# A change to a kernel

A Trainium2 kernel in raw Bass. Each change is traced through the code before it is run; then its result is given, and at the end why.

## The inputs

From the reference program:

~~~python
kernel_name = 'mk_decoder_preln_d1_seqx_r4_7399e6'
~~~

The reference program's inputs, by name, type and shape:

~~~text
x: float32 [4, 512, 1024]
ctx_1024: float32 [4, 1601, 256]
mask_SxS2_ff0: float32 [512, 1601]
L0_attn_wq: float32 [1024, 1024]
L0_attn_wk: float32 [1024, 1024]
L0_attn_wv: float32 [1024, 1024]
L0_attn_wo: float32 [1024, 1024]
L0_ffn_Wq: float32 [64, 1024]
L0_ffn_Wr: float32 [48, 64]
L0_ffn_aux_keys: float32 [256, 64]
L0_ffn_aux_values: float32 [256, 1024]
L0_ffn_Wvd: float32 [64, 1024]
L0_ffn_Wvu: float32 [1024, 64]
L0_ffn_Wu1: float32 [256, 1024]
L0_ffn_bu1: float32 [256]
L0_ffn_Wu2: float32 [1, 256]
L0_ffn_bu2: float32 [1]
L0_ffn_gate_w1: float32 []
L0_ffn_gate_bias: float32 []
L0_ffn_log_rel: float32 [256]
~~~

## The kernel

This version passes the check below. Parts that the changes do not touch are left out, as marked.

~~~python
from contextlib import ExitStack
import concourse.bass as bass
from concourse import mybir
from concourse.alu_op_type import AluOpType as ALU
F32 = mybir.dt.float32
F32R = mybir.dt.float32r
ACT = mybir.ActivationFunctionType
AX = mybir.AxisListType
P = 128
B, S, C = 4, 512, 1024
H, D = 32, 32
G = 8
R = H // G
# ... lines 14 to 16 left out
CC = C // P
KEYS = 1601
KP = 1608
KC = (KP + P - 1) // P
KLAST = KP - (KC - 1) * P
KQ = KP // 4
# ... lines 23 to 33 left out
class Kit:
# ... lines 35 to 38 left out
    def ps(self, name, shape, dt=F32):
        return self.ctx.enter_context(self.nc.psum_tensor(f"{self.name}_{name}", shape, dt))
def semaphores(nc, keep, stage, names):
    return [keep.enter_context(nc.semaphore(f"{stage}_{n}")) for n in names.split()]
def stage_a(nc, keep, passed, x, wqkvT, rope, ident_d, qk_hi, qk_lo, v_dram):
    HT = NT // 2
# ... lines 45 to 75 left out
    with k.ctx:
# ... lines 77 to 96 left out
        Tx = k.ps("Tx", [P, CC, P])
        T = k.ps("T", [P, 2, 4, P])
        M = k.ps("M", [P, 4, 512])
        block = k.ctx.enter_context(nc.Block())
        @block.sync
        def _(sp):
# ... lines 103 to 113 left out
            def store(J, t):
                h, j = J // NJ, J % NJ
                b = h * 2 + t // QT
                if j < NR:
                    kq, cols, r = j // 2, (j % 2) * 512, rope_tile(J, t)
                    row = (kq * B + b) * C + cols
# ... lines 120 to 175 left out
        def _(act):
# ... lines 177 to 188 left out
            def shi(r):
                act.wait_ge(rt_ready, r + 1)
                wait(act, st_out[r % 2], r // 2 * 32)
                nc.scalar.activation(st_hi[:, r % 2, :, :], T[:, r % 2, :, :], ACT.Copy).then_inc(shi_ready, 1)
# ... lines 193 to 195 left out
            for J, t in SLOTS:
# ... lines 197 to 199 left out
                before = behind(J, t)
                if before:
                    shi(before[2])
# ... lines 203 to 207 left out
        def _(dve):
# ... lines 209 to 229 left out
            def xlo(u):
                dve.wait_ge(xhi_ready, u + 1)
                cols = slice((u % HT) * P, (u % HT + 1) * P)
                nc.vector.tensor_tensor(out=XL[:, :, cols], in0=Tx[:, :, :], in1=XH[:, :, cols].bitcast(F32),
# ... lines 234 to 247 left out
            def slo(r):
# ... lines 249 to 251 left out
                nc.vector.tensor_tensor(out=st_lo[:, s, :, :], in0=T[:, s, :, :],
# ... lines 253 to 255 left out
            xlo(0)
            xlo(1)
            split_w(0)
            dve.wait_ge(const_in, 32)
            for n, (J, t) in enumerate(SLOTS):
                u = norm_in(J, t)
                if u is not None:
                    norm(u)
                r = rope_tile(J, t)
                dve.wait_ge(mm_done, n + 1)
                if r is not None:
                    rotate(J, t, r)
                else:
                    v = tiles_before(J, t, False)
                    wait(dve, v_out[v % 2], v // 2 * 16)
                    nc.vector.tensor_copy(vst[:, v % 2, :], M[:, n % 4, :]).then_inc(v_ready, 1)
                if u is not None:
                    xlo(u)
                before = behind(J, t)
                if before:
                    slo(before[2])
                if J == 0 and t == 2:
                    split_w(1)
                if t == HT - 1 and J + 2 < STEPS:
                    split_w(J + 2)
        @block.tensor
        def _(pe):
            def rows_t(u):
                pe.wait_ge(xn_ready, u + 1)
                wait(pe, xlo_ready, u)
                for c in range(CC):
                    last = nc.tensor.transpose(Tx[:, c, :], xn[:, u % 2, c * P:(c + 1) * P], ident[:, :])
                last.then_inc(xt_ready, 1)
            def heads_t(r):
                pe.wait_ge(roped, r + 1)
                wait(pe, slo_ready, r - 1)
                for c in range(4):
                    last = nc.tensor.transpose(T[:, r % 2, c, :], qr[:, r % 2, c * P:(c + 1) * P], ident[:, :])
                last.then_inc(rt_ready, 1)
            def project(J, t):
                n = J * HT + t
                pe.wait_ge(xhi_ready, J // NJ * HT + t + 1)
                pe.wait_ge(xlo_ready, J // NJ * HT + t + 1)
                if n >= 4:
                    j, m = SLOTS[n - 4]
                    if rope_tile(j, m) is not None:
                        pe.wait_ge(ab_ready, rope_tile(j, m) + 1)
                    else:
                        pe.wait_ge(v_ready, tiles_before(j, m, False) + 1)
                for c in range(CC):
                    if t == 0 and c % PC == 0:
                        pe.wait_ge(whi_ready, J * PARTS + c // PC + 1)
                        pe.wait_ge(wlo_ready, J * PARTS + c // PC + 1)
                    for q, (a, w) in enumerate(((XH, WH), (XL, WH), (XH, WL))):
                        last = nc.tensor.matmul(M[:, n % 4, :], a[:, c, t * P:(t + 1) * P], w[:, J % 2, c, :],
                                                start=c == 0 and q == 0, stop=c == CC - 1 and q == 2)
                last.then_inc(mm_done, 1)
            pe.wait_ge(const_in, 32)
            rows_t(0)
            rows_t(1)
            for J, t in SLOTS:
                project(J, t)
                u = norm_in(J, t)
                if u is not None:
                    rows_t(u)
                before = behind(J, t)
                if before:
                    heads_t(before[2])
def wait(eng, sem, value):
    if not isinstance(value, int) or value > 0:
        eng.wait_ge(sem, value)
def apart(eng, sem):
    eng.sem_inc(sem, 1)
def pairs(eng, body, last):
    for it in (0, 1):
        body(it, it % 2)
    with eng.Fori(1, last // 2) as i:
        for s in (0, 1):
            body(2 * i + s, s)
    for it in (last - 1, last):
# ... lines 336 to 343 stand in the diff
    VALUES_AT = {1: 0, 3: 1, 5: 2, 7: 3}
    SPREAD_AT = 11
    INVERT_AT, OUT_AT, SCALE_AT = 2, 11, 15
    SPLIT_AT = 3
    ON_ACT = [n for n in range(NB) if n % 4 == 1]
    k = Kit(nc, "b")
    (const_in, in0, in1, v_in0, v_in1, sc_done, mx_done, ex_done, tr_done, ev_act, ev_dve, pv_done, osb_ready, rinv_ready,
     rexp_ready, rb_ready, ao_ready, aoh_ready, aol_ready, out0, out1) = semaphores(
        nc, keep, "b", "const_in in0 in1 v_in0 v_in1 sc_done mx_done ex_done tr_done ev_act ev_dve pv_done osb_ready rinv_ready "
        "rexp_ready rb_ready ao_ready aoh_ready aol_ready out0 out1")
    in_q, v_in, out_q = [in0, in1], [v_in0, v_in1], [out0, out1]
    def evac_done(eng, count):
        it, n = count
        wait(eng, ev_act, it * len(ON_ACT) + sum(m < n for m in ON_ACT))
        wait(eng, ev_dve, it * (NB - len(ON_ACT)) + sum(m < n for m in range(NB) if m not in ON_ACT))
    with k.ctx:
        ident = k.sb("ident", [P, P])
        causal = k.sb("causal", [P, S])
        Q = k.sb("Q", [P, 2, R, S], F32R)
        K = k.sb("K", [P, 2, R, S], F32R)
        V = k.sb("V", [P, 2, QT, P])
        prob = k.sb("prob", [P, RING, S])
        PT = k.sb("PT", [P, 2, R, QT, S])
        nmax = k.sb("nmax", [P, 2, NB])
        rsum = k.sb("rsum", [P, 2, NB])
        rinv = k.sb("rinv", [P, 2, NB])
        rexp = k.sb("rexp", [P, QT, R, D])
        osb = k.sb("osb", [P, S])
        ao = k.sb("ao", [P, S])
        aoh = k.sb("aoh", [P, 2, S], F32R)
        aol = k.sb("aol", [P, 2, S], F32R)
        SC = k.ps("SC", [P, SCB, S])
        T = k.ps("T", [P, TB, S])
        O = k.ps("O", [P, S])
        block = k.ctx.enter_context(nc.Block())
        last_it = ITS - 1
        def turn(it, s):
            return it // 2 if isinstance(it, int) else (it - s) // 2
        def before(it, n, banks):
            return (it, n - banks) if n >= banks else (it - 1, max(m for m in range(NB) if m % banks == n))
        def inside(it):
            return not isinstance(it, int) or 0 <= it <= last_it
        def shifted(it, n, s, by):
            n += by
            if 0 <= n < NB:
                return it, n, s
            step = 1 if n >= NB else -1
            return (it + step, n - step * NB, 1 - s) if inside(it + step) else None
        @block.sync
        def _(sp):
            def load(it, s):
                wait(sp, sc_done, (it - 1) * NB)
                for buf, kq, order in ((Q, 0, (qk_hi, qk_hi, qk_lo, qk_lo)), (K, 1, (qk_hi, qk_lo, qk_hi, qk_lo))):
                    for r, src in enumerate(order):
                        sp.dma_start(buf[32 * r:32 * r + 32, s, :, :].bitcast(F32),
                                     src[bass.ds(kq * B * C + it * P, P), :]
                                     .rearrange("(j p) t -> p j t", p=D)).then_inc(in_q[s], 16)
                wait(sp, pv_done, it - 1)
                sp.dma_start(V[:, s, :, :], v_dram[bass.ds(it * S, S), :]
                             .rearrange("(k p) d -> p k d", p=P)).then_inc(v_in[s], 16)
            def store(it, s):
                for ready, buf, dst in ((aoh_ready, aoh, ao_hi), (aol_ready, aol, ao_lo)):
                    sp.wait_ge(ready, it + 1)
                    sp.dma_start(dst[bass.ds(it * P, P), :], buf[:, s, :].bitcast(F32)).then_inc(out_q[s], 16)
            def body(it, s):
                if not (isinstance(it, int) and it == last_it):
                    load(it + 1, 1 - s)
                if not (isinstance(it, int) and it < 2):
                    store(it - 2, s)
            sp.dma_start(ident[:, :], ident_d).then_inc(const_in, 16)
            sp.dma_start(causal[:, :], causal_d).then_inc(const_in, 16)
            load(0, 0)
            pairs(sp, body, last_it)
            store(last_it - 1, 1 - last_it % 2)
            store(last_it, last_it % 2)
            for s in range(2):
                sp.wait_ge(out_q[s], ITS // 2 * 32)
        @block.gpsimd
        def _(pool):
            def body(it, s):
                pool.wait_ge(rinv_ready, it + 1)
                wait(pool, rb_ready, it)
                apart(pool, passed["pool"])
                nc.gpsimd.tensor_copy(rexp[:, :, :, :], rinv[:, s, :].rearrange("p (j q) -> p q j", q=QT)
                                      .unsqueeze(3).broadcast_to([P, QT, R, D])).then_inc(rexp_ready, 1)
            pairs(pool, body, last_it)
        @block.tensor
        def _(pe):
            def scores(it, n, s):
                j, qt = n // QT, n % QT
                if n == 0:
                    pe.wait_ge(in_q[s], (turn(it, s) + 1) * 16 * NLOAD)
                i, m = before(it, n, SCB)
                wait(pe, mx_done, i * NB + m + 1)
                cols = max((qt + 1) * P, 256)
                nc.tensor.matmul(SC[:, n % SCB, 0:cols], Q[:, s, j, qt * P:(qt + 1) * P], K[:, s, j, 0:cols],
                                 start=True, stop=True).then_inc(sc_done, 1)
            def transposes(it, n, s):
                pe.wait_ge(ex_done, it * NB + n + 1)
                i, m = before(it, n, TB)
                evac_done(pe, (i, m + 1))
                for c in range(n % QT + 1):
                    last = nc.tensor.transpose(T[:, n % TB, c * P:(c + 1) * P], prob[:, n % RING, c * P:(c + 1) * P],
                                               ident[:, :])
                last.then_inc(tr_done, 1)
            def values(it, c, s):
                if c == 0:
                    pe.wait_ge(v_in[s], (turn(it, s) + 1) * 16)
                    evac_done(pe, (it + 1, 0))
                    wait(pe, ao_ready, it)
                for j in range(R):
                    last = nc.tensor.matmul(O[32 * j:32 * j + 32, c * P:S], V[:, s, c, 32 * j:32 * j + 32],
                                            PT[:, s, j, c, c * P:S], start=c == 0, stop=c == QT - 1)
                if c == QT - 1:
                    last.then_inc(pv_done, 1)
            def spread(it):
                pe.wait_ge(rexp_ready, it + 1)
                pe.wait_ge(osb_ready, it + 1)
                for qt in range(QT):
                    last = nc.tensor.transpose(O[:, qt * P:(qt + 1) * P],
                                               rexp[:, qt, :, :].rearrange("p j d -> p (j d)"), ident[:, :])
                last.then_inc(rb_ready, 1)
            def behind(it, n, s):
                if n in VALUES_AT:
                    values(it - 1, VALUES_AT[n], 1 - s)
                if n == SPREAD_AT:
                    spread(it - 1)
            def body(it, s):
                for n in range(NB):
                    ahead = shifted(it, n, s, AHEAD)
                    if ahead:
                        scores(*ahead)
                    transposes(it, n, s)
                    if not (isinstance(it, int) and it == 0):
                        behind(it, n, s)
            pe.wait_ge(const_in, 32)
            for n in range(AHEAD):
                scores(0, n, 0)
            pairs(pe, body, last_it)
            for n in range(NB):
                behind(ITS, n, ITS % 2)
        @block.scalar
        def _(act):
            def exponent(it, n, s):
                act.wait_ge(mx_done, it * NB + n + 1)
                row = prob[:, n % RING, 0:(n % QT + 1) * P]
                nc.scalar.activation(row, row, ACT.Exp,
                                     bias=nmax[:, s, n:n + 1], scale=-1.0,
                                     accum_out=rsum[:, s, n:n + 1]).then_inc(ex_done, 1)
            def evac(it, n, s):
                j, qt = n // QT, n % QT
                if n == ON_ACT[0]:
                    wait(act, pv_done, it - 1)
                act.wait_ge(tr_done, it * NB + n + 1)
                nc.scalar.activation(PT[:, s, j, 0:qt + 1, qt * P:(qt + 1) * P],
                                     T[:, n % TB, 0:(qt + 1) * P].rearrange("p (c t) -> p c t", t=P),
                                     ACT.Copy).then_inc(ev_act, 1)
            def copy_out(it):
                act.wait_ge(pv_done, it + 1)
                wait(act, ao_ready, it)
                nc.scalar.activation(osb[:, :], O[:, :], ACT.Copy).then_inc(osb_ready, 1)
            def split(it, s):
                act.wait_ge(ao_ready, it + 1)
                wait(act, out_q[s], turn(it, s) * 32)
                nc.scalar.activation(aoh[:, s, :], ao[:, :], ACT.Copy).then_inc(aoh_ready, 1)
            def behind(it, n, s):
                old = shifted(it, n, s, -LAG)
                if old and old[1] in ON_ACT and inside(old[0]):
                    evac(*old)
                if n == OUT_AT and inside(it - 1):
                    copy_out(it - 1)
                if n == SPLIT_AT and inside(it - 2):
                    split(it - 2, s)
            def body(it, s):
                for n in range(NB):
                    exponent(it, n, s)
                    behind(it, n, s)
            pairs(act, body, last_it)
            for it in (ITS, ITS + 1):
                for n in range(NB):
                    behind(it, n, it % 2)
        @block.vector
        def _(dve):
            def maxima(it, n, s):
                qt = n % QT
                cols = (qt + 1) * P
                dve.wait_ge(sc_done, it * NB + n + 1)
                wait(dve, tr_done, it * NB + n - RING + 1)
                apart(dve, passed["dve"])
                nc.vector.tensor_tensor_reduce(out=prob[:, n % RING, 0:cols], in0=SC[:, n % SCB, 0:cols],
                                               in1=causal[:, S - cols:S], scale=1.0, scalar=3e38, op0=ALU.add,
                                               op1=ALU.min, accum_out=nmax[:, s, n:n + 1]).then_inc(mx_done, 1)
            def evac(it, n, s):
                j, qt = n // QT, n % QT
                if n == 0:
                    wait(dve, pv_done, it - 1)
                dve.wait_ge(tr_done, it * NB + n + 1)
                nc.vector.tensor_copy(PT[:, s, j, 0:qt + 1, qt * P:(qt + 1) * P],
                                      T[:, n % TB, 0:(qt + 1) * P].rearrange("p (c t) -> p c t", t=P)).then_inc(ev_dve, 1)
            def invert(it, s):
                dve.wait_ge(ex_done, (it + 1) * NB)
                nc.vector.reciprocal(rinv[:, s, :], rsum[:, s, :]).then_inc(rinv_ready, 1)
            def scale(it):
                dve.wait_ge(osb_ready, it + 1)
                dve.wait_ge(rb_ready, it + 1)
                wait(dve, aol_ready, it)
                nc.vector.tensor_tensor(out=ao[:, :], in0=O[:, :], in1=osb[:, :], op=ALU.mult).then_inc(ao_ready, 1)
            def split(it, s):
                dve.wait_ge(aoh_ready, it + 1)
                nc.vector.tensor_tensor(out=aol[:, s, :], in0=ao[:, :], in1=aoh[:, s, :].bitcast(F32),
                                        op=ALU.subtract).then_inc(aol_ready, 1)
            def behind(it, n, s):
                old = shifted(it, n, s, -LAG)
                if old and old[1] not in ON_ACT and inside(old[0]):
                    evac(*old)
                if n == INVERT_AT and inside(it - 1):
                    invert(it - 1, 1 - s)
                if n == SCALE_AT and inside(it - 1):
                    scale(it - 1)
                if n == SPLIT_AT and inside(it - 2):
                    split(it - 2, s)
            def body(it, s):
                for n in range(NB):
                    maxima(it, n, s)
                    behind(it, n, s)
            dve.wait_ge(const_in, 32)
            pairs(dve, body, last_it)
            for it in (ITS, ITS + 1):
                for n in range(NB):
                    behind(it, n, it % 2)
def stage_c(nc, keep, passed, x, woT, ident_d, ao_hi, ao_lo, x1, q2_hi, q2_lo):
    k = Kit(nc, "c")
    (const_in, w_in, whi_ready, wlo_ready, in0, in1, mm_done, res_ready, chain_s, var_ready, rstd_ready, xn_ready,
     xt_ready, hi_ready, lo_ready, x1_out0, x1_out1, q_out0, q_out1, expo_ready) = semaphores(
        nc, keep, "c", "const_in w_in whi_ready wlo_ready in0 in1 mm_done res_ready chain var_ready rstd_ready "
        "xn_ready xt_ready hi_ready lo_ready x1_out0 x1_out1 q_out0 q_out1 expo_ready")
    in_q, x1_out, q_out = [in0, in1], [x1_out0, x1_out1], [q_out0, q_out1]
    NLOAD = 3
    QSCALE = -1.0 / D ** 0.5
    with k.ctx:
        ident = k.sb("ident", [P, P])
        wraw = k.sb("wraw", [P, 2, CC, 512])
        WH = k.sb("WH", [P, 2, CC, 512], F32R)
        WL = k.sb("WL", [P, 2, CC, 512], F32R)
        AH = k.sb("AH", [P, 2, CC, P], F32R)
        AL = k.sb("AL", [P, 2, CC, P], F32R)
        xb = k.sb("x", [P, 2, C])
        res = k.sb("res", [P, 2, C])
        xn = k.sb("xn", [P, C])
        stats = k.sb("stats", [P, 2, 6])
        mv = k.sb("mv", [P, 2])
        veps = k.sb("veps", [P, 1])
        rstd = k.sb("rstd", [P, 1])
        expo = k.sb("expo", [P, 1])
        QH = k.sb("QH", [P, 2, CC, P], F32R)
        QL = k.sb("QL", [P, 2, CC, P], F32R)
        M = k.ps("M", [P, 4, 512])
        T = k.ps("T", [P, 2, CC, P])
        block = k.ctx.enter_context(nc.Block())
        @block.sync
        def _(sp):
            def load(b, qt):
                s = qt % 2
                n = b * QT + qt
                wait(sp, mm_done, 2 * n - 2)
                wait(sp, res_ready, 2 * n - 2)
                for src, dst in ((ao_hi, AH), (ao_lo, AL)):
                    sp.dma_start(dst[:, s, :, :].bitcast(F32),
                                 src[bass.ds(b * C, C), qt * P:(qt + 1) * P]
                                 .rearrange("(c p) t -> p c t", p=P)).then_inc(in_q[s], 16)
                sp.dma_start(xb[:, s, :], x[bass.ds(b * S + qt * P, P), :]).then_inc(in_q[s], 16)
            def store(b, qt):
                s = qt % 2
                n = b * QT + qt
                sp.wait_ge(res_ready, 2 * n + 2)
                sp.dma_start(x1[bass.ds(b * G * S, G * S), :].rearrange("(g q p) c -> q p g c", q=QT, p=P)[qt],
                             res[:, s, :].rearrange("p (g c) -> p g c", g=G)).then_inc(x1_out[s], 16)
                for ready, buf, dst in ((hi_ready, QH, q2_hi), (lo_ready, QL, q2_lo)):
                    sp.wait_ge(ready, n + 1)
                    sp.dma_start(dst[bass.ds(b * C, C), qt * P:(qt + 1) * P].rearrange("(c p) t -> p c t", p=P),
                                 buf[:, s, :, :].bitcast(F32)).then_inc(q_out[s], 16)
            for half in range(2):
# ... lines 626 to 651 left out
        def _(act):
# ... lines 653 to 655 left out
            with act.Fori(0, B) as b:
                for qt in range(QT):
                    act.wait_ge(xt_ready, b * QT + qt + 1)
                    act.wait_ge(q_out[qt % 2], (b * 2 + qt // 2) * 32)
                    nc.scalar.activation(QH[:, qt % 2, :, :], T[:, qt % 2, :, :], ACT.Copy,
                                         scale=QSCALE).then_inc(hi_ready, 1)
        @block.vector
        def _(dve):
# ... lines 664 to 668 left out
            def low(b, qt):
                dve.wait_ge(hi_ready, b * QT + qt + 1)
                nc.vector.scalar_tensor_tensor(out=QL[:, qt % 2, :, :], in0=T[:, qt % 2, :, :], scalar=QSCALE,
                                               in1=QH[:, qt % 2, :, :].bitcast(F32), op0=ALU.mult,
                                               op1=ALU.subtract).then_inc(lo_ready, 1)
            with dve.Fori(0, B) as b:
                chain.base, chain.n = b * 2 * QT, 0
                for qt in range(QT):
# ... lines 677 to 680 left out
                    for half in range(2):
                        cols = slice(half * 512, half * 512 + 512)
                        dve.wait_ge(mm_done, 2 * n + half + 1)
                        nc.vector.tensor_tensor(out=res[:, s, cols], in0=M[:, 2 * s + half, :], in1=xb[:, s, cols],
# ... lines 685 to 698 left out
        def _(pe):
            pe.wait_ge(const_in, 16)
            def rows_t(b, qt):
                pe.wait_ge(xn_ready, b * QT + qt + 1)
                wait(pe, lo_ready, b * QT + qt - 1)
                for c in range(CC):
                    last = nc.tensor.transpose(T[:, qt % 2, c, :], xn[:, c * P:(c + 1) * P], ident[:, :])
# ... lines 706 to 727 left out
def stage_d(nc, keep, passed, ident_d, mask_d, ctxT, ctxV, low_rows, q2_hi, q2_lo, x1, x2):
    NB = R * QT
    AHEAD = 3
    NLOAD = 6
    RING = 8
# ... lines 733 to 744 left out
    (const_in, in0, in1, kraw_in, kraw_hi, k_ready, neg_ready, sc_done, mx_done, ex_done, tr_done, ev_act, ev_dve,
     pv_done, osb_ready, red_ready, rinv_ready, part_ready, sum_ready, out0, out1) = semaphores(
        nc, keep, "d", "const_in in0 in1 kraw_in kraw_hi k_ready neg_ready sc_done mx_done ex_done tr_done ev_act "
        "ev_dve pv_done osb_ready red_ready rinv_ready part_ready sum_ready out0 out1")
    in_q, out_q = [in0, in1], [out0, out1]
    ev = {"act": ev_act, "dve": ev_dve}
# ... lines 751 to 760 left out
    def before(use, it):
        i = 0 if use == FLUSH else ORDER.index(use)
        if i >= 3:
            return ORDER[i - 3], it
        return [u for m, u in enumerate(ORDER) if m % 3 == i][-1], it - 1
    with k.ctx:
# ... lines 767 to 769 left out
        Q = k.sb("Q", [P, 2, R, S], F32R)
        kraw = k.sb("kraw", [P, KP])
        K = k.sb("K", [P, 2, KP], F32R)
# ... lines 773 to 775 left out
        prob = k.sb("prob", [P, RING, KP])
# ... lines 777 to 783 left out
        SC = k.ps("SC", [P, 2, 2, 512])
        T = k.ps("T", [P, 3, 512])
        O = k.ps("O", [P, R * P])
# ... lines 787 to 791 left out
        def _(sp):
            def load(it, s):
# ... lines 794 to 797 left out
                for r, src in enumerate((q2_hi, q2_hi, q2_lo, q2_lo)):
                    sp.dma_start(Q[32 * r:32 * r + 32, s, :, :].bitcast(F32),
# ... lines 800 to 837 left out
        def _(pe):
            def scores(it, n, s, half):
# ... lines 840 to 844 left out
                for c in range(2):
                    part_ = half * 2 + c
                    last = nc.tensor.matmul(SC[:, half, c, 0:KQ], Q[:, s, j, qt * P:(qt + 1) * P],
                                            K[:, s, part_ * KQ:(part_ + 1) * KQ], start=True, stop=True)
                last.then_inc(sc_done, 1)
            def bank(use, it):
                u, i = before(use, it)
# ... lines 852 to 854 left out
            def transposes(it, n, g):
# ... lines 856 to 859 left out
                for c in range(4):
                    last = nc.tensor.transpose(T[:, b, c * P:(c + 1) * P],
                                               prob[:, n % RING, (4 * g + c) * P:(4 * g + c + 1) * P], ident[:, :])
                last.then_inc(tr_done, 1)
            def last_chunk(it, qt):
                b = bank(("last", qt), it)
                for j in range(R):
                    last = nc.tensor.transpose(T[0:KLAST, b, j * P:(j + 1) * P],
                                               prob[:, (qt * R + j) % RING, (KC - 1) * P:KP], ident[:, :])
                last.then_inc(tr_done, 1)
            def values(it, qt, s, r):
# ... lines 871 to 875 left out
                for c in range(4):
# ... lines 877 to 880 left out
                    else:
                        cols = slice(c * P, (c + 1) * P)
                        last = nc.tensor.matmul(O[tile, cols], V[0:KLAST, s, KC - 1, :],
                                                PT[0:KLAST, qt % 2, KC - 1, cols], start=False, stop=True)
                if r == 3:
                    last.then_inc(pv_done, 1)
            def way_out(it, qt, at, at_it):
                b = bank(at, at_it)
                pe.wait_ge(osb_ready, it * QT + qt + 1)
                for j in range(R):
                    last = nc.tensor.transpose(T[:, b, j * P:(j + 1) * P], osb[:, j * P:(j + 1) * P], ident[:, :])
                last.then_inc(tr_done, 1)
            def body(it, s):
                for n in range(NB):
                    qt, j = n // R, n % R
                    ahead = n + AHEAD
# ... lines 897 to 911 left out
                    if j == R - 1:
                        last_chunk(it, qt)
                        if none:
                            b = bank(("out", 0), 0)
                            for m in range(R):
                                last = nc.tensor.transpose(T[:, b, m * P:(m + 1) * P], prob[:, m, 0:P], ident[:, :])
# ... lines 918 to 921 left out
            for n in range(AHEAD):
# ... lines 923 to 929 left out
        def _(act):
            def exponent(it, n, s):
                act.wait_ge(mx_done, (it * NB + n + 1) * 2)
                nc.scalar.activation(prob[:, n % RING, :], prob[:, n % RING, :], ACT.Exp,
                                     bias=nmax[:, s, 1, n:n + 1], scale=-1.0,
                                     accum_out=rsum[:, s, n:n + 1]).then_inc(ex_done, 1)
            def evac(it, n, g):
# ... lines 937 to 941 left out
                nc.scalar.activation(PT[:, qt % 2, 4 * g:4 * g + 4, j * P:(j + 1) * P],
                                     T[:, slot_of(use), :].rearrange("p (c t) -> p c t", t=P),
# ... lines 944 to 948 left out
            def split_keys(it, s):
                act.wait_ge(kraw_in, (it + 1) * 64)
                wait(act, sc_done, (it - 1) * NB * 2)
                nc.scalar.activation(K[:, s, :], kraw[:, :], ACT.Copy).then_inc(kraw_hi, 1)
# ... lines 953 to 972 left out
        def _(dve):
            def maxima(it, n, s, half):
# ... lines 975 to 986 left out
                cols = slice(half * 2 * KQ, (half + 1) * 2 * KQ)
                apart(dve, passed["dve"])
                nc.vector.tensor_tensor_reduce(
                    out=prob[:, n % RING, cols].rearrange("p (c k) -> p c k", k=KQ), in0=SC[:, half, :, 0:KQ],
                    in1=mask[:, qt, cols].rearrange("p (c k) -> p c k", k=KQ), scale=1.0, scalar=start,
                    op0=ALU.add, op1=ALU.min, accum_out=nmax[:, s, half, n:n + 1]).then_inc(mx_done, 1)
            def evac(it, use):
                dve.wait_ge(tr_done, filled(use, it))
                b = slot_of(use)
                if use[0] == "full":
# ... lines 997 to 1000 left out
                    src = T[:, b, :].rearrange("p (c t) -> p c t", t=P)
                else:
                    out, src = PT[0:KLAST, use[1] % 2, KC - 1, :], T[0:KLAST, b, :]
                nc.vector.tensor_copy(out, src).then_inc(ev_dve, 1)
            def finish(it, qt, s, use, at_it):
# ... lines 1006 to 1008 left out
                nc.vector.tensor_reduce(out=red[:, :, :], in_=T[:, slot_of(use), :]
                                        .rearrange("p (j k d) -> p j d k", j=R, k=4), axis=AX.X,
                                        op=ALU.add).then_inc(ev_dve, 1)
                nc.vector.reciprocal(rinv[:, qt % 2, :], rsum[:, s, qt * R:(qt + 1) * R]).then_inc(rinv_ready, 1)
                dve.wait_ge(ev_dve, count(use, at_it)[1])
# ... lines 1014 to 1018 left out
            def split_keys(it, s):
                dve.wait_ge(kraw_hi, it + 1)
                nc.vector.scalar_tensor_tensor(out=K[:, s, :], in0=K[:, s, :].bitcast(F32), scalar=lows[:, :],
                                               in1=kraw[:, :], op0=ALU.mult, op1=ALU.add).then_inc(k_ready, 1)
            def body(it, s):
                last = isinstance(it, int) and it == last_it
                for n in range(NB):
                    qt, j = n // R, n % R
                    ahead = n + AHEAD
# ... lines 1028 to 1034 left out
                    if j == R - 1:
                        evac(it, ("last", qt))
                        if isinstance(it, int) and it == 0 and qt == 0:
                            dve.wait_ge(tr_done, filled(("out", 0), 0))
                            nc.vector.tensor_copy(osb0[:, :], T[:, slot_of(("out", 0)), 0:1]).then_inc(ev_dve, 1)
# ... lines 1040 to 1051 left out
            for n in range(AHEAD):
# ... lines 1053 to 1056 left out
def stage_e(nc, keep, passed, ident_d, w1_d, wrT_d, keysT_d, avT_d, wvdT_d, wvuT_d, vecs_d, scal_d, x2, out):
# ... lines 1058 to 1069 left out
    with outer.ctx:
# ... lines 1071 to 1084 left out
        with k.ctx:
# ... lines 1086 to 1101 left out
            T = k.ps("T", [P, 2, CC, P])
            U = k.ps("U", [P, 2, 512])
            QP = k.ps("QP", [P, 512])
            AP_ = k.ps("AVP", [P, 512])
# ... lines 1106 to 1138 left out
            def _(pe):
# ... lines 1140 to 1146 left out
                def rows_t(t, m):
                    pe.wait_ge(hn_ready, t + 1)
                    wait(pe, ht_ready, t - 1)
                    for c in range(CC):
                        last = nc.tensor.transpose(T[:, m % 2, c, :], hn[:, m % 2, c * P:(c + 1) * P], ident[:, :])
# ... lines 1152 to 1178 left out
            def _(act):
# ... lines 1180 to 1184 left out
                def copy_t(t, m):
                    act.wait_ge(xt_ready, t + 1)
                    wait(act, um_ready, t - 1)
                    nc.scalar.activation(hT[:, m % 2, :, :], T[:, m % 2, :, :], ACT.Copy).then_inc(ht_ready, 1)
# ... lines 1189 to 1261 left out
def stage_e2(nc, keep, passed, ident, X2, keysT, wrT, rkT, AV, wvuT, log_rel, scal, QT_, varh, learn, out):
# ... lines 1263 to 1272 left out
    with k.ctx:
# ... lines 1274 to 1298 left out
        TOT = k.ps("TOT", [P, 512])
        RQ = k.ps("RQ", [P, 512])
        RA = k.ps("RA", [P, 2, NS])
        WT = k.ps("WT", [P, 512])
        TV = k.ps("TV", [P, 512])
        OUT = k.ps("OUT", [P, 2, 512])
# ... lines 1305 to 1491 left out
def layout(i):
# ... lines 1493 to 1501 left out
    return {
        "x": g["x"].reshape(TOK, C),
        "woT": np.ascontiguousarray(g["L0_attn_wo"].T),
# ... lines 1505 to 1507 left out
        "wqkvT": np.ascontiguousarray(np.concatenate([g["L0_attn_wq"], g["L0_attn_wk"], g["L0_attn_wv"]]).T),
        "w1": chunks(np.concatenate([g["L0_ffn_Wq"], g["L0_ffn_Wu1"]]).T),
        "wrT": np.ascontiguousarray(g["L0_ffn_Wr"].T),
        "keysT": np.ascontiguousarray(g["L0_ffn_aux_keys"].T),
        "avT": chunks(g["L0_ffn_aux_values"].T),
        "wvdT": chunks(g["L0_ffn_Wvd"].T),
        "wvuT": np.ascontiguousarray(g["L0_ffn_Wvu"].T),
# ... lines 1515 to 1530 left out
~~~

## The check

Each version is built for the chip and then run in the instruction-level simulator with its race detector on. The run must end, and the outputs must be finite and agree with the reference within bounds. A version can fail by a data race, a semaphore race, a deadlock, NaN or inf, wrong values, a read of memory that it has not written, or a refusal by the build. The simulator fills memory that was never written with NaN and refuses most reads of bytes that still belong to an earlier tile. The race detector takes semaphore waits and drains, with what follows from them, as order. Queue order serves between TensorE's matmuls and transposes, except in the row-tile case below; on another engine it does not order a compute instruction's write after an earlier compute instruction's read, whatever the distance. It also counts as data races, when nothing orders them, two engines on one PSUM bank and 32-partition quadrant, reads included; two matmuls from different row tiles of one tiling mode into one bank and quadrant; and two Pool instructions in which different Q7 cores both read or both write the same 16 partitions, the cores being counted from each operand's start partition. A wait on an engine's compute instruction covers its earlier compute instructions. Most reads of SBUF or PSUM bytes last written under another tensor's name are refused, padding included.

## Change 1, to the kernel above

~~~diff
--- before.py
+++ after.py
@@ -336,8 +336,8 @@
         body(it, it % 2)
 def stage_b(nc, keep, passed, ident_d, causal_d, qk_hi, qk_lo, v_dram, ao_hi, ao_lo):
     NB = R * QT
-    LAG = 5
-    AHEAD = LAG + 1
+    LAG = 3
+    AHEAD = LAG + 2
     RING = 8
     NLOAD = 8
     SCB, TB = 3, 4
~~~

### Trace

1. The single hunk is in stage_b. `LAG` goes from 5 to 3 and `AHEAD` from 6 (`LAG + 1`) to 5 (`LAG + 2`). `LAG` is read through `shifted(it, n, s, -LAG)` in both `behind` functions of ACT and DVE. It sets when T banks are evacuated into PT and when ev_act/ev_dve rise. `AHEAD` sets which `scores` PE issues before each `transposes`, and so touches the SC banks, sc_done and mx_done. It also sets the prologue `for n in range(AHEAD)`.

2. Constants. R = H // G = 4. QT is on a left-out line, but `rexp` as [P, QT, R, D] being transposed into `O[:, qt * P:(qt + 1) * P]` of width S = 512, and VALUES_AT holding chunks 0 to 3, give QT = 4. So NB = 16. SCB = 3, TB = 4, RING = 8. ON_ACT = [1, 5, 9, 13]; DVE evacuates the other twelve.

3. Prologue and first trips of it = 0. PE issues scores 0 to 4. Scores 3 waits `mx_done` >= 1 and scores 4 waits >= 2. DVE runs maxima 0 and 1 with no evac before them, so this opens. At PE n = 0, scores 5 waits mx_done >= 3, met by maxima 2. Then transposes 0 waits ex_done >= 1. The first DVE evac is evac(0) at slot 3, waiting tr_done >= 1, which is available.

4. Middle trip, n = 6. PE issues scores 11, which waits for maxima 8, mx_done >= 9. Before maxima 8 on DVE stands the evac of slot 7, evac(4), needing tr_done >= 5. PE has already issued transposes 5, so it opens. Transposes 6 waits for evac(2), which DVE does at slot 5. The general slack: scores n+5 needs maxima n+2, preceded by evac(n-2), and transposes up to n-1 are issued. That leaves one step of room.

5. Does the same slack hold where the score index wraps? `before(it, n, banks)` for n < 3 returns `(it - 1, max(m for m in range(NB) if m % banks == n))`. For n = 0 that is m = 15, because 15 % 3 = 0. Scores(1, 0) uses bank 0, whose last user is n = 15, only one score earlier instead of three. The wait is mx_done >= 0 * 16 + 15 + 1 = 16.

6. Where PE meets that wait: `ahead = shifted(it, n, s, AHEAD)` reaches 16 at n = 11. `scores(*ahead)` stands before `transposes(it, n, s)`. So PE stops at n = 11 having issued transposes 0 to 10, and tr_done can reach only 11. Scores 0 to 15 have all been issued, so sc_done can reach 16.

7. What DVE must do to give mx_done = 16. Its order is maxima(n), then `behind(n)`. At slot 14 it runs maxima 14 (mx_done = 15), then `shifted(0, 14, 0, -3)` gives n = 11. Since 11 % 4 = 3, it is not in ON_ACT, so DVE executes `evac(0, 11, 0)`. That has `dve.wait_ge(tr_done, it * NB + n + 1)`, which is tr_done >= 12. Maxima 15 stands behind this wait in the same DVE stream.

8. Can anything else raise either count? mx_done is incremented only in `maxima`. tr_done is incremented only in `transposes`, on PE. Transposes 11 follows the blocked scores(1, 0). PE waits for mx_done 16 while holding tr_done at 11; DVE waits for tr_done 12 while holding mx_done at 15. The cycle is closed and independent of timing.

9. Check against the earlier constants, to see that the count is sound. With AHEAD = 6 the wrapped score is met at n = 10, with transposes 0 to 9 issued, tr_done = 10. With LAG = 5, slot 14 gives n = 9, which belongs to ACT; the last DVE evac before maxima 15 is evac(8) at slot 13, needing tr_done >= 9. That opens, which agrees with the passing version.

10. Remaining places. ACT `exponent` 14 needs mx_done 15 and then ACT waits at exponent 15, so it offers no way out. PT reuse stays guarded by `wait(dve, pv_done, it - 1)` at n == 0 and by ACT's own wait at `ON_ACT[0]`. T bank reuse stays guarded by `evac_done(pe, (i, m + 1))`, and SC reuse by mx_done. The prob ring keeps `wait(dve, tr_done, it * NB + n - RING + 1)`, so no access loses its order. The buffers keep their sizes, so space does not change.

11. Weighing: the waits still cover every reuse, so no race is foreseen ahead of the stop. The cycle between PE at scores(1, 0) and DVE at evac(0, 11) arises in the first iteration on every schedule. The forecast is a deadlock in stage_b.

Verdict before the run: it deadlocks (chance of passing: 2 in 100).

### Result

The version deadlocked.

~~~text
DeadlockException: Deadlock detected!
simulate(): machine quiescent with 20 timeline(s) still parked — deadlock:
  core 0 I-5306: parked on SemWait { wait: SyncWait { sync_type: semaphore, id: 143, ant_name: Some("b_pv_done"), wait_mode: sem_ge_imm, wait_value: Some(1), wait_reg: None }, receive_overhead_ns: 0 }
  core 0 I-5438: parked on SemWait { wait: SyncWait { sync_type: semaphore, id: 145, ant_name: Some("b_rinv_ready"), wait_mode: sem_ge_imm, wait_value: Some(1), wait_reg: None }, receive_overhead_ns: 8 }
  core 0 I-5558: parked on SemWait { wait: SyncWait { sync_type: semaphore, id: 138, ant_name: Some("b_mx_done"), wait_mode: sem_ge_imm, wait_value: Some(16), wait_reg: None }, receive_overhead_ns: 29 }
  core 0 I-6575: parked on SemWait { wait: SyncWait { sync_type: semaphore, id: 138, ant_name: Some("b_mx_done"), wait_mode: sem_ge_imm, wait_value: Some(16), wait_reg: None }, receive_overhead_ns: 8 }
[cut]
~~~

## Trying a fix

Steps 5 to 8 found this fault: `b_mx_done` parked at 16 fits `scores(1, 0)`, standing before `transposes(0, 11, 0)`, and ACT's exponent 15. The cut message shows no `tr_done` wait. The repair issues transposes 11 before that score, keeping both new constants.

~~~diff
--- before.py
+++ after.py
@@ -471,8 +471,8 @@
             def body(it, s):
                 for n in range(NB):
+                    transposes(it, n, s)
                     ahead = shifted(it, n, s, AHEAD)
                     if ahead:
                         scores(*ahead)
-                    transposes(it, n, s)
                     if not (isinstance(it, int) and it == 0):
                         behind(it, n, s)
~~~

At n = 11 PE now brings `tr_done` to 12 before it waits for `mx_done` 16, so `evac(0, 11, 0)` opens and maxima 15 follows. Elsewhere `scores` n+5 needs maxima n+2, preceded by evac n-2, with transposes n issued. Transposes n needs only score n, issued already. Values and spread keep their places after the score. No wait or buffer changes. The remaining risk is a hidden cycle through the scale or a left-out line, and it looks small. Chance of passing: 93 in 100.

The patched version passed the check.

The pass confirms that issuing transposes 11 first opens the turn; the patched version was not run on a chip. It cures the fault and keeps both constants, but each score now also stands behind transposes n, so part of the lookahead is given up. The forecast's "needs only score n" is false: `evac_done` is waited for too. "Elsewhere" fails at n = 12 and 13, whose scores need maxima 13 and 14.

## Why change 1 failed

The rule comes from the code: each engine's stream stops at its wait, so whatever a wait needs has to be reachable without anything that stands behind it. Before the change, the wrapped score had one more transposes in front of it than DVE needed before maxima 15. A chip would hang too; the Trainium skill's page on debugging hangs lists unsatisfiable semaphore waits as a usual cause of hangs.

The trace in hindsight. Steps 5 to 8 decided it and hold. Step 9's recount holds: 10 transposes issued against 9 needed in the earlier passing version. Step 4's one step of room holds away from the wrap. The deadlock did not test step 10's view that no reuse loses its order; the patched version's pass, with the same constants and every wait unchanged, agrees with it. Step 2 took QT from shapes, its definition being left out.

To carry over. When a pipeline's lag or lookahead changes, find the shortest reuse distance, which lies at the wrap where the bank count does not divide the items per iteration, and compare, for each engine, what must be issued before that wait with what the other engine waits for first.
